# LayerNorm, ReLU and halving neighbour aggregation over an adjacency matrix, plus residual

A Trainium2 kernel in raw Bass, and a series of changes to it. Each change is traced through the code, then its result is given.

The kernel normalises `x`, multiplies the rectified rows by `weight` and keeps the result as three bf16 parts in `support`. Row tiles of `adj` become masks of 0 or 16384; for each of 32 column steps the Tensor engine updates four PSUM banks `chain[c]`, and the Scalar engine's `weigh` turns each bank into bf16 weights by writing the sum as an int16 bit pattern. Eight groups of four tiles run, chains 2 and 3 trailing chains 0 and 1 by `LAG` = 16 steps, and products gather in `acc`. The Vector engine builds masks, per-partition totals and the columns that `fuse` rewrites, and adds the results to `xb`, while Pool prepares constants and the low part of `support`. Semaphores such as `chain_ready`, `w_ready`, `fused` and `totals_t_ready` order all of it.

## The reference

~~~python
import numpy as np
import jax
import jax.numpy as jnp
def _softmax(x, axis=-1):
    return jax.nn.softmax(x, axis=axis)
def _gelu(x):
    return jax.nn.gelu(x, approximate=True)
def _silu(x):
    return jax.nn.silu(x)
def _sigmoid(x):
    return jax.nn.sigmoid(x)
def _layernorm(x, axis=-1, eps=1e-05):
    m = jnp.mean(x, axis=axis, keepdims=True)
    v = jnp.var(x, axis=axis, keepdims=True)
    return (x - m) / jnp.sqrt(v + eps)
def _scatter_add(tgt, idx, src, axis=0):
    return tgt.at[idx].add(src)
def _segment_sum(src, seg, n):
    return jax.ops.segment_sum(src, seg, n)
kernel_name = 'mk_adj_preln_d1_adj_r2_474416'
def setup_inputs(seed: int=0):
    np.random.seed(seed)
    _w = jnp.asarray
    def _rec_inputs():
        import jax
        import jax.numpy as jnp
        _gk = jax.random.key(seed)
        x = -9.806e-05 + 1 * jax.random.normal(jax.random.fold_in(_gk, 1), (4096, 64), jnp.float32)
        _a = jax.random.bernoulli(jax.random.fold_in(_gk, 2), 0.00390625, (4096, 4096))
        _af = _a.astype(jnp.float32)
        adj = _af
        return (x, adj)
    x, adj = _rec_inputs()
    def _L0_gnn_setup():
        import jax, jax.numpy as jnp
        import numpy as np
        N, D_IN, D_OUT = (4096, 64, 64)
        MAX_NEIGH = 100
        DECAY = 0.5
        key = jax.random.key(seed)
        k1, k2, k3, k4 = jax.random.split(key, 4)
        stdv = 1.0 / np.sqrt(D_OUT)
        inputs = {'input': jax.random.normal(k1, (N, D_IN), dtype=jnp.float32), 'adj': jax.random.randint(k2, (N, N), 0, 2).astype(jnp.float32), 'weight': jax.random.uniform(k3, (D_IN, D_OUT), minval=-stdv, maxval=stdv, dtype=jnp.float32), 'bias': jax.random.uniform(k4, (D_OUT,), minval=-stdv, maxval=stdv, dtype=jnp.float32)}
        return inputs
    _L0_gnn_all = _L0_gnn_setup()
    _L0_gnn_in = {k: v for k, v in _L0_gnn_all.items() if k in ('weight', 'bias')}
    del _L0_gnn_all
    return {'x': x, 'adj': adj, 'L0_gnn_weight': _L0_gnn_in['weight'], 'L0_gnn_bias': _L0_gnn_in['bias']}
def reference(x, adj, L0_gnn_weight, L0_gnn_bias):
    import jax
    import jax.numpy as jnp
    def _L0_gnn_ref(input, adj, weight, bias):
        import jax, jax.numpy as jnp
        import numpy as np
        N, D_IN, D_OUT = (4096, 64, 64)
        MAX_NEIGH = 100
        DECAY = 0.5
        support = input @ weight
        mask = (adj != 0).astype(support.dtype)
        rank = jnp.cumsum(mask, axis=1)
        deg = rank[:, -1:]
        k = jnp.minimum(deg, float(MAX_NEIGH))
        pos = rank - (deg - k)
        w = mask * jnp.where(pos > 0, DECAY ** (k - pos), 0.0)
        out = w @ support + bias
        return out
    h = jnp.maximum(_layernorm(x, axis=-1), 0.0)
    x = x + _L0_gnn_ref(h, adj, L0_gnn_weight, L0_gnn_bias)
    return x
_drawn_inputs = setup_inputs
def setup_inputs(seed=0):
    import zlib
    import numpy as np
    out = dict(_drawn_inputs(seed))
    spreads = {}
    factors = {}
    for name, (base, spread) in spreads.items():
        noise = np.random.default_rng([zlib.crc32(name.encode()), seed]).standard_normal(out[name].shape)
        drawn = base * np.exp(spread * noise) if base else spread * noise
        out[name] = jnp.asarray(drawn.astype(out[name].dtype))
    for name, factor in factors.items():
        out[name] = (out[name] * factor).astype(out[name].dtype)
    return out
~~~

## The kernel

This version passes the check below.

~~~python
import concourse.bass as bass
from concourse import mybir
from contextlib import ExitStack
def gnn_decay_kernel(nc, x, adj, weight, bias, out):
    fp32 = mybir.dt.float32
    bf16 = mybir.dt.bfloat16
    i16 = mybir.dt.int16
    ALU = mybir.AluOpType
    ACT = mybir.ActivationFunctionType
    AX = mybir.AxisListType
    N, D = x.shape
    P = 128
    T = N // P
    NT = N // P
    GT = 4
    NG = NT // GT
    NC = GT
    LAG = T // 2
    AHEAD = 5
    TURN = 8
    MAX_NEIGH = 100
    STEP = 128.0
    OWN = 128 * STEP
    FUSED = 6
    SCALE = 2.0 ** (127 - MAX_NEIGH)
    EPS = 1e-5
    LEVELS = T.bit_length() - 1
    RND = 4
    RT = T // RND
    ROUNDS = range(RND - 1, -1, -1)
    adj_t = adj.rearrange("(n q) j -> n q j", q=P)
    out_p = out.rearrange("(m k q) d -> m q k d", q=P, k=2)
    ctx = ExitStack()
    with ctx:
        def sb(name, shape, dt):
            return ctx.enter_context(nc.sbuf_tensor(name, shape, dt))
        def pb(name, shape, dt):
            return ctx.enter_context(nc.psum_tensor(name, shape, dt))
        def sem(name):
            return ctx.enter_context(nc.semaphore(name))
        adj_f = sb("adj_f", [P, GT, N], fp32)
        masks = sb("masks", [P, 2, GT, N], bf16)
        part_sums = [sb(f"part_sums{l}", [P, 2 * P, T >> (l + 1)], bf16) for l in range(LEVELS - 1)]
        totals = sb("totals", [P, 2, GT, P], bf16)
        totals_t = sb("totals_t", [P, 2, GT, P], bf16)
        w_t = sb("w_t", [P, NC, 2, P], bf16)
        support = sb("support", [P, T, 3, D], bf16)
        x_rows = sb("x_rows", [P, NT, D], fp32)
        xb = x_rows
        bias_b = sb("bias_b", [P, D], fp32)
        sum_a = sb("sum_a", [P, 2, D], fp32)
        sum_b = sb("sum_b", [P, 2, D], fp32)
        x_cols = sb("x_cols", [P, T, D], fp32)
        cen = sb("cen", [P, T, D], fp32)
        h = x_cols
        h_t = sb("h_t", [P, T // 2, P], fp32)
        rest = sb("rest", [P, T, D], fp32)
        sq = rest
        row_sum = sb("row_sum", [P, T], fp32)
        mean = sb("mean", [P, T], fp32)
        sq_sum = sb("sq_sum", [P, T], fp32)
        var_eps = sb("var_eps", [P, T], fp32)
        std, rough, newton_a, newton_b = (sb(n, [P, T], fp32) for n in ("std", "rough", "newton_a", "newton_b"))
        rstd = sb("rstd", [P, T], fp32)
        w2 = sb("w2", [P, P], fp32)
        ident_f = sb("ident_f", [P, P], fp32)
        ident = sb("ident", [P, P], bf16)
        diag_past = sb("diag_past", [P, P], bf16)
        behind = sb("behind", [P, P], bf16)
        ones = sb("ones", [P, P], bf16)
        offset = sb("offset", [P, P], bf16)
        chain = [pb(f"chain{c}", [P, 512], fp32) for c in range(NC)]
        acc = pb("acc", [P, 2, 2, 512], fp32)
        def support_ps(n):
            return (chain[2], chain[3], acc[:, 1, 0, :], acc[:, 1, 1, :])[n]
        x_loaded = sem("x_loaded")
        rows_loaded = sem("rows_loaded")
        weight_loaded = sem("weight_loaded")
        adj_loaded = [sem(f"adj_loaded{k}") for k in range(GT)]
        zeroed = sem("zeroed")
        w2_zeroed = sem("w2_zeroed")
        consts_ready = sem("consts_ready")
        ln_step = sem("ln_step")
        sum_ready = sem("sum_ready")
        mean_ready = sem("mean_ready")
        cen_ready = sem("cen_ready")
        sq_ready = sem("sq_ready")
        std_ready = sem("std_ready")
        h_ready = sem("h_ready")
        h_turned = sem("h_turned")
        h_t_ready = sem("h_t_ready")
        support_ps_ready = sem("support_ps_ready")
        high_ready = sem("high_ready")
        rest_ready = sem("rest_ready")
        low_ready = sem("low_ready")
        middle_ready = sem("middle_ready")
        mask_ready = sem("mask_ready")
        halved = sem("halved")
        fused = sem("fused")
        totals_ready = sem("totals_ready")
        totals_turned = sem("totals_turned")
        totals_t_ready = sem("totals_t_ready")
        chain_ready = [sem(f"chain_ready{c}") for c in range(NC)]
        w_ready = [sem(f"w_ready{c}") for c in range(NC)]
        pair_ready = sem("pair_ready")
        low_added = sem("low_added")
        middle_added = sem("middle_added")
        rows_done = sem("rows_done")
        stored = sem("stored")
        block = ctx.enter_context(nc.Block())
        @block.sync
        def _(sp):
            sp.dma_start(x_cols[:, :, :], x.rearrange("(p t) d -> p t d", t=T)).then_inc(x_loaded, 16)
            for k in range(GT):
                sp.dma_start(adj_f[:, k, :], adj_t[k]).then_inc(adj_loaded[k], 16)
            with sp.Fori(1, NG) as g:
                for k in range(GT):
                    sp.wait_ge(mask_ready, GT * g + (k + 1 - GT))
                    sp.dma_start(adj_f[:, k, :], adj_t[GT * g + k]).then_inc(adj_loaded[k], 16)
            with sp.Fori(0, 2 * NG) as q:
                sp.wait_ge(rows_done, q + 2)
                sp.dma_start(out_p[q], xb[:, bass.ds(2 * q, 2), :]).then_inc(stored, 16)
            sp.wait_ge(stored, 16 * 2 * NG)
        @block.gpsimd
        def _(pool):
            nc.gpsimd.memset(w2[:, :], 0.0).then_inc(w2_zeroed, 1)
            nc.gpsimd.memset(ident_f[:, :], 0.0).then_inc(zeroed, 1)
            nc.gpsimd.memset(ident[:, :], 0.0).then_inc(zeroed, 1)
            nc.gpsimd.memset(diag_past[:, :], 0.0).then_inc(zeroed, 1)
            nc.gpsimd.memset(behind[:, :], -STEP / OWN).then_inc(zeroed, 1)
            nc.gpsimd.memset(ones[:, :], 1.0).then_inc(consts_ready, 1)
            nc.gpsimd.memset(offset[:, :], -(OWN - MAX_NEIGH * STEP) / P).then_inc(consts_ready, 1)
            pool.wait_ge(zeroed, 4)
            for m, value in ((ident_f, 1.0), (ident, 1.0), (diag_past, -(OWN + STEP) / OWN)):
                nc.gpsimd.affine_select(out=m[:, :], in_=m[:, :], compare_op=ALU.not_equal, fill=value, base=0,
                                        pattern=[[-1, P]], channel_multiplier=1).then_inc(consts_ready, 1)
            nc.gpsimd.affine_select(out=behind[:, :], in_=behind[:, :], compare_op=ALU.is_gt, fill=0.0, base=0,
                                    pattern=[[-1, P]], channel_multiplier=1).then_inc(consts_ready, 1)
            pool.wait_ge(mean_ready, 1)
            nc.gpsimd.tensor_tensor(cen[:, :, :], x_cols[:, :, :], mean[:, :].unsqueeze(2).to_broadcast([P, T, D]),
                                    ALU.subtract).then_inc(cen_ready, 1)
            pool.wait_ge(ln_step, 7)
            pool.wait_ge(cen_ready, 1)
            for r in ROUNDS:
                ts = slice(r * RT, (r + 1) * RT)
                nc.gpsimd.tensor_tensor(h[:, ts, :], cen[:, ts, :],
                                        rstd[:, ts].unsqueeze(2).to_broadcast([P, RT, D]),
                                        ALU.mult).then_inc(h_ready, 1)
            for n, r in enumerate(ROUNDS):
                ts = slice(r * RT, (r + 1) * RT)
                if n < 2:
                    pool.wait_ge(middle_ready, n + 1)
                else:
                    pool.wait_ge(rest_ready, n + 1)
                    nc.gpsimd.tensor_copy(support[:, ts, 1, :], rest[:, ts, :]).then_inc(middle_ready, 1)
                    pool.wait_ge(middle_ready, n + 1)
                nc.gpsimd.tensor_tensor(support[:, ts, 2, :], rest[:, ts, :], support[:, ts, 1, :],
                                        ALU.subtract).then_inc(low_ready, 1)
            pool.wait_ge(rows_loaded, 32)
            nc.gpsimd.tensor_tensor(xb[:, :, :], x_rows[:, :, :],
                                    bias_b[:, :].unsqueeze(1).to_broadcast([P, NT, D]),
                                    ALU.add).then_inc(rows_done, 1)
        @block.scalar
        def _(act):
            act.wait_ge(w2_zeroed, 1)
            act.dma_start(w2[0:D, 0:D], weight).then_inc(weight_loaded, 16)
            act.dma_start(w2[D:2 * D, D:2 * D], weight).then_inc(weight_loaded, 16)
            act.dma_start(bias_b[:, :], bias.rearrange("(a d) -> a d", a=1).to_broadcast([P, D]))\
               .then_inc(rows_loaded, 16)
            act.wait_ge(cen_ready, 1)
            nc.scalar.activation(sq[:, :, :], cen[:, :, :], ACT.Square).then_inc(sq_ready, 1)
            act.wait_ge(ln_step, 2)
            nc.scalar.activation(std[:, :], var_eps[:, :], ACT.Sqrt).then_inc(std_ready, 1)
            def turn_h(n):
                r = ROUNDS[n]
                act.wait_ge(h_turned, n + 1)
                nc.scalar.activation(h_t[:, 4 * r:4 * r + 4, :],
                                     acc[:, 1, n % 2, :].rearrange("p (a b) -> p a b", a=4),
                                     ACT.Relu).then_inc(h_t_ready, 1)
            def high_part(n):
                r = ROUNDS[n]
                act.wait_ge(support_ps_ready, n + 1)
                nc.scalar.activation(support[:, r * RT:(r + 1) * RT, 0, :],
                                     support_ps(n).rearrange("p (t d) -> p t d", d=D),
                                     ACT.Copy, scale=SCALE).then_inc(high_ready, 1)
            def middle_part(n):
                ts = slice(ROUNDS[n] * RT, (ROUNDS[n] + 1) * RT)
                act.wait_ge(rest_ready, n + 1)
                nc.scalar.activation(support[:, ts, 1, :], rest[:, ts, :], ACT.Copy).then_inc(middle_ready, 1)
            for n in range(RND + 1):
                if n < RND:
                    turn_h(n)
                if n:
                    high_part(n - 1)
                if n == RND - 1:
                    act.dma_start(x_rows[:, :, :], x.rearrange("(n q) d -> q n d", q=P)).then_inc(rows_loaded, 16)
            def turn_out(v, i):
                b, p = i // 2 % 2, i % 2
                act.wait_ge(totals_turned, 4 * v + (i + 1))
                nc.scalar.activation(totals_t[:, b, 2 * p:2 * p + 2, :],
                                     acc[:, b, p, 6 * D:6 * D + P].bitcast(bf16).rearrange("p (k i) -> p k i", k=2),
                                     ACT.Copy).then_inc(totals_t_ready, 1)
            def weigh(c, n, slot):
                act.wait_ge(chain_ready[c], n + 1)
                nc.scalar.activation(w_t[:, c, slot, :].bitcast(i16), chain[c][:, :P],
                                     ACT.Relu).then_inc(w_ready[c], 1)
            def phase(v, i, first, last):
                for n in range(LAG):
                    if n == LAG - AHEAD + 1 and not isinstance(v, int) or (
                            n == LAG - AHEAD + 1 and isinstance(v, int) and i + 1 < 2 * NG):
                        turn_out(v, i + 1)
                    for c in range(NC):
                        m = LAG * (i - c // 2) + n
                        if not (first and c >= 2) and not (last and c < 2):
                            weigh(c, 4 * LAG * v + m, m % 2)
            turn_out(0, 0)
            middle_part(0)
            middle_part(1)
            phase(0, 0, True, False)
            for i in (1, 2, 3):
                phase(0, i, False, False)
            with act.Fori(0, NG // 2 - 2) as v:
                for i in (4, 5, 6, 7):
                    phase(v, i, False, False)
            for i in range(2 * NG - 4, 2 * NG + 1):
                phase(0, i, False, i == 2 * NG)
        @block.vector
        def _(dve):
            dve.wait_ge(x_loaded, 16)
            nc.vector.reduce_sum(row_sum[:, :], x_cols[:, :, :], AX.X).then_inc(sum_ready, 1)
            dve.wait_ge(sum_ready, 1)
            nc.vector.tensor_scalar(mean[:, :], row_sum[:, :], 1.0 / D, None, ALU.mult).then_inc(mean_ready, 1)
            def mask(v, i, h2):
                b, k, g = i // 2 % 2, i % 2 * 2 + h2, i // 2
                dve.wait_ge(adj_loaded[k], 32 * v + 16 * (g + 1))
                if g >= 2:
                    dve.wait_ge(chain_ready[k], 2 * T * v + T * (g - 1))
                nc.vector.tensor_scalar(masks[:, b, k, :], adj_f[:, k, :], 0.0, OWN,
                                        ALU.not_equal, ALU.mult).then_inc(mask_ready, 1)
            def tiles(i):
                b, p = i // 2 % 2, i % 2
                return masks[:, b, 2 * p:2 * p + 2, :].rearrange("q k (p t) -> q (k p) t", t=T)
            def halve(v, i, l):
                b, p = i // 2 % 2, i % 2
                half = T >> (l + 1)
                if l:
                    dve.wait_ge(halved, 4 * (LEVELS - 1) * v + ((LEVELS - 1) * i + l))
                    src = part_sums[l - 1]
                else:
                    dve.wait_ge(mask_ready, 8 * v + 2 * (i + 1))
                    src = tiles(i)
                if half > 1:
                    nc.vector.tensor_tensor(part_sums[l][:, :, :], src[:, :, 0:half], src[:, :, half:2 * half],
                                            ALU.add).then_inc(halved, 1)
                else:
                    nc.vector.tensor_tensor(totals[:, b, 2 * p:2 * p + 2, :].rearrange("q k p -> q (k p)"),
                                            src[:, :, 0], src[:, :, 1], ALU.add).then_inc(totals_ready, 1)
            def fuse(i):
                m = tiles(i)
                nc.vector.scalar_tensor_tensor(out=m[:, :, 0:FUSED], in0=m[:, :, 1:FUSED + 1],
                                               scalar=-(OWN + STEP) / OWN, in1=m[:, :, 0:FUSED], op0=ALU.mult,
                                               op1=ALU.add).then_inc(fused, 1)
            def combine(v, i, part):
                b, p = i // 2 % 2, i % 2
                ps = acc[:, b, p, 0:6 * D].rearrange("q (k s d) -> q k s d", k=2, s=3)
                rows = xb[:, bass.ds(8 * v + 2 * i, 2), :]
                if part == 0:
                    dve.wait_ge(pair_ready, 4 * v + (i + 1))
                    nc.vector.tensor_tensor(sum_a[:, :, :], ps[:, :, 2, :], rows, ALU.add).then_inc(low_added, 1)
                if part == 1:
                    dve.wait_ge(low_added, 4 * v + (i + 1))
                    nc.vector.tensor_tensor(sum_b[:, :, :], ps[:, :, 1, :], sum_a[:, :, :],
                                            ALU.add).then_inc(middle_added, 1)
                if part == 2:
                    dve.wait_ge(middle_added, 4 * v + (i + 1))
                    nc.vector.tensor_tensor(rows, ps[:, :, 0, :], sum_b[:, :, :], ALU.add).then_inc(rows_done, 1)
            def rest_part(n):
                ts = slice(ROUNDS[n] * RT, (ROUNDS[n] + 1) * RT)
                dve.wait_ge(high_ready, n + 1)
                nc.vector.scalar_tensor_tensor(
                    out=rest[:, ts, :], in0=support_ps(n).rearrange("p (t d) -> p t d", d=D), scalar=SCALE,
                    in1=support[:, ts, 0, :], op0=ALU.mult, op1=ALU.subtract).then_inc(rest_ready, 1)
            def rstd_rows():
                dve.wait_ge(sq_ready, 1)
                nc.vector.reduce_sum(sq_sum[:, :], sq[:, :, :], AX.X).then_inc(ln_step, 1)
                dve.wait_ge(ln_step, 1)
                nc.vector.tensor_scalar(var_eps[:, :], sq_sum[:, :], 1.0 / D, EPS, ALU.mult, ALU.add)\
                    .then_inc(ln_step, 1)
                dve.wait_ge(std_ready, 1)
                nc.vector.reciprocal(rough[:, :], std[:, :]).then_inc(ln_step, 1)
                dve.wait_ge(ln_step, 3)
                nc.vector.tensor_tensor(newton_a[:, :], rough[:, :], rough[:, :], ALU.mult).then_inc(ln_step, 1)
                dve.wait_ge(ln_step, 4)
                nc.vector.tensor_tensor(newton_b[:, :], newton_a[:, :], var_eps[:, :], ALU.mult).then_inc(ln_step, 1)
                dve.wait_ge(ln_step, 5)
                nc.vector.tensor_scalar(newton_a[:, :], newton_b[:, :], -0.5, 1.5, ALU.mult, ALU.add)\
                    .then_inc(ln_step, 1)
                dve.wait_ge(ln_step, 6)
                nc.vector.tensor_tensor(rstd[:, :], newton_a[:, :], rough[:, :], ALU.mult).then_inc(ln_step, 1)
            mask(0, 0, 0)
            rstd_rows()
            mask(0, 0, 1)
            for l in range(LEVELS):
                halve(0, 0, l)
            rest_part(0)
            rest_part(1)
            def pair(v, i):
                mask(v, i, 0)
                mask(v, i, 1)
                for l in range(LEVELS):
                    halve(v, i, l)
                    if i >= 4 and l == 1:
                        fuse(i)
                    if i >= 4 and 1 <= l <= 3:
                        combine(v, i - 4, l - 1)
            pair(0, 1)
            rest_part(2)
            rest_part(3)
            fuse(0)
            fuse(1)
            for i in (2, 3):
                pair(0, i)
                fuse(i)
            dve.wait_ge(rows_done, 1)
            with dve.Fori(0, NG // 2 - 1) as v:
                for i in (4, 5, 6, 7):
                    pair(v, i)
            for i in range(4):
                for part in range(3):
                    combine(NG // 2 - 1, i, part)
        @block.tensor
        def _(pe):
            pe.wait_ge(consts_ready, 5)
            def turn_h(n):
                pe.wait_ge(h_ready, n + 1)
                if n >= 2:
                    pe.wait_ge(h_t_ready, n - 1)
                for q in range(4):
                    t = ROUNDS[n] * RT + 2 * q
                    last = nc.tensor.transpose(acc[:, 1, n % 2, q * P:(q + 1) * P],
                                               h[:, t:t + 2, :].rearrange("p t d -> p (t d)"), ident_f[:, :])
                last.then_inc(h_turned, 1)
            def make_support(n):
                pe.wait_ge(h_t_ready, n + 1)
                for q in range(4):
                    last = nc.tensor.matmul(support_ps(n)[:, q * P:(q + 1) * P], h_t[:, 4 * ROUNDS[n] + q, :],
                                            w2[:, :], start=True, stop=True)
                last.then_inc(support_ps_ready, 1)
            pe.wait_ge(weight_loaded, 32)
            for n in range(RND + 1):
                if n < RND:
                    turn_h(n)
                if n:
                    make_support(n - 1)
            def turn_totals(u, j, p):
                q = 2 * j + p
                pe.wait_ge(totals_ready, 4 * u + (q + 1))
                if q >= 3:
                    pe.wait_ge(rows_done, 4 * u + (q - 2))
                for k in (2 * p, 2 * p + 1):
                    at = 6 * D + k % 2 * P // 2
                    last = nc.tensor.transpose(acc[:, j % 2, p, at:at + P // 2].bitcast(bf16), totals[:, j % 2, k, :],
                                               ident[:, :])
                last.then_inc(totals_turned, 1)
            def columns(b, c, s):
                return masks[:, b, c, :].rearrange("q (p t) -> q p t", t=T)[:, :, T - 1 - s]
            def count(u, j, c, s):
                b = j % 2
                if s == 0:
                    pe.wait_ge(totals_t_ready, 4 * u + (2 * j + c // 2 + 1))
                if not (isinstance(u, int) and u == 0 and j == 0 and s == 0):
                    pe.wait_ge(w_ready[c], 2 * T * u + (T * j + s))
                if s == T - FUSED:
                    pe.wait_ge(fused, 4 * u + (2 * j + c // 2 + 1))
                if s == 0:
                    nc.tensor.matmul(chain[c][:, :P], behind[:, :], totals_t[:, b, c, :],
                                     start=True, stop=False, skip_group_check=True)
                    nc.tensor.matmul(chain[c][:, :P], offset[:, :], ones[:, :],
                                     start=False, stop=False, skip_group_check=True)
                elif s < T - FUSED:
                    nc.tensor.matmul(chain[c][:, :P], columns(b, c, s - 1), diag_past[:, :],
                                     start=False, stop=False, skip_group_check=True)
                nc.tensor.matmul(chain[c][:, :P], columns(b, c, s), ident[:, :],
                                 start=False, stop=True, skip_group_check=True).then_inc(chain_ready[c], 1)
            def product(b, c, s):
                at = c % 2 * 3 * D
                mm = nc.tensor.matmul(acc[:, b, c // 2, at:at + 3 * D], w_t[:, c, s % 2, :],
                                      support[:, T - 1 - s, :, :].rearrange("p s d -> p (s d)"),
                                      start=(s == 0 and c % 2 == 0), stop=(s == T - 1), skip_group_check=True)
                if s == T - 1 and c % 2:
                    mm.then_inc(pair_ready, 1)
            def beat(u, j, c, s, first):
                count(u, j, c, s)
                if s:
                    if first and c < 2 and (s - 1) % RT == 0:
                        pe.wait_ge(low_ready, (s - 1) // RT + 1)
                    product(j % 2, c, s - 1)
                elif not first:
                    product(1 - j % 2, c, T - 1)
            def group(u, j, first, after):
                for s in range(T):
                    if s == LAG - AHEAD:
                        turn_totals(u, j, 1)
                    if s == T - AHEAD and after:
                        turn_totals(u, j + 1, 0)
                    for c in (0, 1):
                        beat(u, j, c, s, first)
                    for c in (2, 3):
                        if s >= LAG:
                            beat(u, j, c, s - LAG, first)
                        elif not first:
                            beat(u, j - 1, c, s + T - LAG, False)
            turn_totals(0, 0, 0)
            group(0, 0, True, True)
            with pe.Fori(0, NG // 2 - 1) as u:
                for j in (1, 2):
                    group(u, j, False, True)
            group(0, NG - 1, False, False)
            for c in (0, 1):
                pe.wait_ge(w_ready[c], NG * T)
                product(1, c, T - 1)
            for s in range(T - LAG, T):
                for c in (2, 3):
                    beat(0, NG - 1, c, s, False)
            for c in (2, 3):
                pe.wait_ge(w_ready[c], NG * T)
                product(1, c, T - 1)
_INS = ["x", "adj", "L0_gnn_weight", "L0_gnn_bias"]
def kernel(**inputs):
    import numpy as np
    import concourse.bacc as bacc
    from concourse import mybir as mb
    from concourse.bass_utils import run_bass_kernel_spmd
    nc = bacc.Bacc("TRN2", target_bir_lowering=False, num_devices=1)
    arrays, args = {}, []
    for name in _INS:
        a = np.ascontiguousarray(inputs[name])
        arrays[f"in_{name}"] = a
        args.append(nc.dram_tensor(f"in_{name}", a.shape, mb.dt.from_np(a.dtype), kind="ExternalInput").ap())
    shape = inputs["x"].shape
    args.append(nc.dram_tensor("out_0", shape, mb.dt.float32, kind="ExternalOutput").ap())
    gnn_decay_kernel(nc, *args)
    r = run_bass_kernel_spmd(nc, [arrays], core_ids=[0])
    return r.results[0]["out_0"]
~~~

## The check

Each version is built for the chip and then run in the instruction-level simulator with its race detector on. The run must end, and the outputs must be finite and agree with the reference within bounds. A version can fail by a data race (a PSUM bank conflict among them), a semaphore race, a deadlock, NaN or inf, wrong values, a read of memory that it has not written, or a refusal by the build. The simulator fills memory that was never written with NaN and refuses most reads of bytes that still belong to an earlier tile.

## Change 1, to the kernel above

~~~diff
--- before.py
+++ after.py
@@ -17,11 +17,10 @@
     NC = GT
     LAG = T // 2
     AHEAD = 5
-    TURN = 8
     MAX_NEIGH = 100
     STEP = 128.0
     OWN = 128 * STEP
-    FUSED = 6
+    FUSED = (4, 8)
     SCALE = 2.0 ** (127 - MAX_NEIGH)
     EPS = 1e-5
     LEVELS = T.bit_length() - 1
@@ -206,8 +205,7 @@
                                      ACT.Relu).then_inc(w_ready[c], 1)
             def phase(v, i, first, last):
                 for n in range(LAG):
-                    if n == LAG - AHEAD + 1 and not isinstance(v, int) or (
-                            n == LAG - AHEAD + 1 and isinstance(v, int) and i + 1 < 2 * NG):
+                    if n == LAG - AHEAD + 1 and i + 1 < 2 * NG:
                         turn_out(v, i + 1)
                     for c in range(NC):
                         m = LAG * (i - c // 2) + n
@@ -255,10 +253,10 @@
                 else:
                     nc.vector.tensor_tensor(totals[:, b, 2 * p:2 * p + 2, :].rearrange("q k p -> q (k p)"),
                                             src[:, :, 0], src[:, :, 1], ALU.add).then_inc(totals_ready, 1)
-            def fuse(i):
+            def fuse(i, steps):
                 m = tiles(i)
-                nc.vector.scalar_tensor_tensor(out=m[:, :, 0:FUSED], in0=m[:, :, 1:FUSED + 1],
-                                               scalar=-(OWN + STEP) / OWN, in1=m[:, :, 0:FUSED], op0=ALU.mult,
+                nc.vector.scalar_tensor_tensor(out=m[:, :, 0:steps], in0=m[:, :, 1:steps + 1],
+                                               scalar=-(OWN + STEP) / OWN, in1=m[:, :, 0:steps], op0=ALU.mult,
                                                op1=ALU.add).then_inc(fused, 1)
             def combine(v, i, part):
                 b, p = i // 2 % 2, i % 2
@@ -310,17 +308,17 @@
                 for l in range(LEVELS):
                     halve(v, i, l)
                     if i >= 4 and l == 1:
-                        fuse(i)
+                        fuse(i, FUSED[1])
                     if i >= 4 and 1 <= l <= 3:
                         combine(v, i - 4, l - 1)
             pair(0, 1)
             rest_part(2)
             rest_part(3)
-            fuse(0)
-            fuse(1)
+            fuse(0, FUSED[0])
+            fuse(1, FUSED[0])
             for i in (2, 3):
                 pair(0, i)
-                fuse(i)
+                fuse(i, FUSED[1])
             dve.wait_ge(rows_done, 1)
             with dve.Fori(0, NG // 2 - 1) as v:
                 for i in (4, 5, 6, 7):
@@ -366,18 +364,19 @@
                 return masks[:, b, c, :].rearrange("q (p t) -> q p t", t=T)[:, :, T - 1 - s]
             def count(u, j, c, s):
                 b = j % 2
+                steps = FUSED[not (isinstance(u, int) and u == 0 and j == 0)]
                 if s == 0:
                     pe.wait_ge(totals_t_ready, 4 * u + (2 * j + c // 2 + 1))
                 if not (isinstance(u, int) and u == 0 and j == 0 and s == 0):
                     pe.wait_ge(w_ready[c], 2 * T * u + (T * j + s))
-                if s == T - FUSED:
+                if s == T - steps:
                     pe.wait_ge(fused, 4 * u + (2 * j + c // 2 + 1))
                 if s == 0:
                     nc.tensor.matmul(chain[c][:, :P], behind[:, :], totals_t[:, b, c, :],
                                      start=True, stop=False, skip_group_check=True)
                     nc.tensor.matmul(chain[c][:, :P], offset[:, :], ones[:, :],
                                      start=False, stop=False, skip_group_check=True)
-                elif s < T - FUSED:
+                elif s < T - steps:
                     nc.tensor.matmul(chain[c][:, :P], columns(b, c, s - 1), diag_past[:, :],
                                      start=False, stop=False, skip_group_check=True)
                 nc.tensor.matmul(chain[c][:, :P], columns(b, c, s), ident[:, :],
~~~

The change replaces the single `FUSED` width by the pair `(4, 8)`, with 4 for `fuse(0)`, `fuse(1)` and the first group in `count`, and shortens the `turn_out` condition. Two things are to be checked: whether `steps` in `count` equals the width `fuse` applied for every chain and loop index, and whether each `fused` wait precedes the first read of a rewritten `masks` column.

`group(0, 0, True, True)` passes `u` = 0 and `j` = 0, so its beats take `FUSED[0]`, 4. Chains 0 and 1 finish there and match `fuse(0, FUSED[0])`. Chains 2 and 3 run only steps 0 to 15 there. Their steps 16 to 31 come from `beat(u, j - 1, c, s + T - LAG, False)` inside `with pe.Fori(0, NG // 2 - 1) as u`, where `u` is a loop value, not an int, so `steps` is 8. But `fuse(1, FUSED[0])` rewrote slots 0 to 3 alone.

At steps 24 to 27 `count` issues no `diag_past` matmul, while slots 7 to 4 are unfused. A neighbour in slots 8 to 5 thus leaves its 16384 in `chain[c]`. A second neighbour in that cell gives 16384 + 12800 - 128n, a bf16 exponent field of 228 - n. With n = 0 the weight is 2^101; `support` carries `SCALE` = 2^27, so the product passes the fp32 range once an unscaled support entry reaches 1.

The `fused` wait for 2 stands at step 24, ahead of the rewritten slots. Order holds; the width does not, and the sums overflow to infinity.

Verdict: it produces NaN or inf.

Result: the version produced NaN or inf.

~~~text
NonfiniteError: unnamed has 10 nonfinite elements, 0.04069010416666667%
~~~

## Change 2, to the kernel above

This one passes the check and is taken as given; a later change starts from it.

~~~diff
--- before.py
+++ after.py
@@ -17,11 +17,10 @@
     NC = GT
     LAG = T // 2
     AHEAD = 5
-    TURN = 8
     MAX_NEIGH = 100
     STEP = 128.0
     OWN = 128 * STEP
-    FUSED = 6
+    FUSED = (4, 8)
     SCALE = 2.0 ** (127 - MAX_NEIGH)
     EPS = 1e-5
     LEVELS = T.bit_length() - 1
@@ -206,8 +205,7 @@
                                      ACT.Relu).then_inc(w_ready[c], 1)
             def phase(v, i, first, last):
                 for n in range(LAG):
-                    if n == LAG - AHEAD + 1 and not isinstance(v, int) or (
-                            n == LAG - AHEAD + 1 and isinstance(v, int) and i + 1 < 2 * NG):
+                    if n == LAG - AHEAD + 1 and i + 1 < 2 * NG:
                         turn_out(v, i + 1)
                     for c in range(NC):
                         m = LAG * (i - c // 2) + n
@@ -255,10 +253,10 @@
                 else:
                     nc.vector.tensor_tensor(totals[:, b, 2 * p:2 * p + 2, :].rearrange("q k p -> q (k p)"),
                                             src[:, :, 0], src[:, :, 1], ALU.add).then_inc(totals_ready, 1)
-            def fuse(i):
+            def fuse(i, steps):
                 m = tiles(i)
-                nc.vector.scalar_tensor_tensor(out=m[:, :, 0:FUSED], in0=m[:, :, 1:FUSED + 1],
-                                               scalar=-(OWN + STEP) / OWN, in1=m[:, :, 0:FUSED], op0=ALU.mult,
+                nc.vector.scalar_tensor_tensor(out=m[:, :, 0:steps], in0=m[:, :, 1:steps + 1],
+                                               scalar=-(OWN + STEP) / OWN, in1=m[:, :, 0:steps], op0=ALU.mult,
                                                op1=ALU.add).then_inc(fused, 1)
             def combine(v, i, part):
                 b, p = i // 2 % 2, i % 2
@@ -310,17 +308,17 @@
                 for l in range(LEVELS):
                     halve(v, i, l)
                     if i >= 4 and l == 1:
-                        fuse(i)
+                        fuse(i, FUSED[1])
                     if i >= 4 and 1 <= l <= 3:
                         combine(v, i - 4, l - 1)
             pair(0, 1)
             rest_part(2)
             rest_part(3)
-            fuse(0)
-            fuse(1)
+            fuse(0, FUSED[0])
+            fuse(1, FUSED[1])
             for i in (2, 3):
                 pair(0, i)
-                fuse(i)
+                fuse(i, FUSED[1])
             dve.wait_ge(rows_done, 1)
             with dve.Fori(0, NG // 2 - 1) as v:
                 for i in (4, 5, 6, 7):
@@ -366,18 +364,19 @@
                 return masks[:, b, c, :].rearrange("q (p t) -> q p t", t=T)[:, :, T - 1 - s]
             def count(u, j, c, s):
                 b = j % 2
+                steps = FUSED[not (isinstance(u, int) and u == 0 and j == 0 and c < 2)]
                 if s == 0:
                     pe.wait_ge(totals_t_ready, 4 * u + (2 * j + c // 2 + 1))
                 if not (isinstance(u, int) and u == 0 and j == 0 and s == 0):
                     pe.wait_ge(w_ready[c], 2 * T * u + (T * j + s))
-                if s == T - FUSED:
+                if s == T - steps:
                     pe.wait_ge(fused, 4 * u + (2 * j + c // 2 + 1))
                 if s == 0:
                     nc.tensor.matmul(chain[c][:, :P], behind[:, :], totals_t[:, b, c, :],
                                      start=True, stop=False, skip_group_check=True)
                     nc.tensor.matmul(chain[c][:, :P], offset[:, :], ones[:, :],
                                      start=False, stop=False, skip_group_check=True)
-                elif s < T - FUSED:
+                elif s < T - steps:
                     nc.tensor.matmul(chain[c][:, :P], columns(b, c, s - 1), diag_past[:, :],
                                      start=False, stop=False, skip_group_check=True)
                 nc.tensor.matmul(chain[c][:, :P], columns(b, c, s), ident[:, :],
~~~

## Change 3, to the kernel above

~~~diff
--- before.py
+++ after.py
@@ -21,7 +21,7 @@
     MAX_NEIGH = 100
     STEP = 128.0
     OWN = 128 * STEP
-    FUSED = 6
+    FUSED = 8
     SCALE = 2.0 ** (127 - MAX_NEIGH)
     EPS = 1e-5
     LEVELS = T.bit_length() - 1
@@ -71,8 +71,6 @@
         offset = sb("offset", [P, P], bf16)
         chain = [pb(f"chain{c}", [P, 512], fp32) for c in range(NC)]
         acc = pb("acc", [P, 2, 2, 512], fp32)
-        def support_ps(n):
-            return (chain[2], chain[3], acc[:, 1, 0, :], acc[:, 1, 1, :])[n]
         x_loaded = sem("x_loaded")
         rows_loaded = sem("rows_loaded")
         weight_loaded = sem("weight_loaded")
@@ -148,12 +146,7 @@
                                         ALU.mult).then_inc(h_ready, 1)
             for n, r in enumerate(ROUNDS):
                 ts = slice(r * RT, (r + 1) * RT)
-                if n < 2:
-                    pool.wait_ge(middle_ready, n + 1)
-                else:
-                    pool.wait_ge(rest_ready, n + 1)
-                    nc.gpsimd.tensor_copy(support[:, ts, 1, :], rest[:, ts, :]).then_inc(middle_ready, 1)
-                    pool.wait_ge(middle_ready, n + 1)
+                pool.wait_ge(middle_ready, n + 1)
                 nc.gpsimd.tensor_tensor(support[:, ts, 2, :], rest[:, ts, :], support[:, ts, 1, :],
                                         ALU.subtract).then_inc(low_ready, 1)
             pool.wait_ge(rows_loaded, 32)
@@ -181,7 +174,7 @@
                 r = ROUNDS[n]
                 act.wait_ge(support_ps_ready, n + 1)
                 nc.scalar.activation(support[:, r * RT:(r + 1) * RT, 0, :],
-                                     support_ps(n).rearrange("p (t d) -> p t d", d=D),
+                                     chain[2 + n % 2][:, :].rearrange("p (t d) -> p t d", d=D),
                                      ACT.Copy, scale=SCALE).then_inc(high_ready, 1)
             def middle_part(n):
                 ts = slice(ROUNDS[n] * RT, (ROUNDS[n] + 1) * RT)
@@ -206,8 +199,7 @@
                                      ACT.Relu).then_inc(w_ready[c], 1)
             def phase(v, i, first, last):
                 for n in range(LAG):
-                    if n == LAG - AHEAD + 1 and not isinstance(v, int) or (
-                            n == LAG - AHEAD + 1 and isinstance(v, int) and i + 1 < 2 * NG):
+                    if n == LAG - AHEAD + 1 and i + 1 < 2 * NG:
                         turn_out(v, i + 1)
                     for c in range(NC):
                         m = LAG * (i - c // 2) + n
@@ -260,6 +252,12 @@
                 nc.vector.scalar_tensor_tensor(out=m[:, :, 0:FUSED], in0=m[:, :, 1:FUSED + 1],
                                                scalar=-(OWN + STEP) / OWN, in1=m[:, :, 0:FUSED], op0=ALU.mult,
                                                op1=ALU.add).then_inc(fused, 1)
+            def turn_out(v, i):
+                b, p = i // 2 % 2, i % 2
+                dve.wait_ge(totals_turned, 4 * v + (i + 1))
+                nc.vector.tensor_copy(totals_t[:, b, 2 * p:2 * p + 2, :],
+                                      acc[:, b, p, 6 * D:6 * D + P].bitcast(bf16).rearrange("p (k i) -> p k i", k=2))\
+                    .then_inc(totals_t_ready, 1)
             def combine(v, i, part):
                 b, p = i // 2 % 2, i % 2
                 ps = acc[:, b, p, 0:6 * D].rearrange("q (k s d) -> q k s d", k=2, s=3)
@@ -278,7 +276,7 @@
                 ts = slice(ROUNDS[n] * RT, (ROUNDS[n] + 1) * RT)
                 dve.wait_ge(high_ready, n + 1)
                 nc.vector.scalar_tensor_tensor(
-                    out=rest[:, ts, :], in0=support_ps(n).rearrange("p (t d) -> p t d", d=D), scalar=SCALE,
+                    out=rest[:, ts, :], in0=chain[2 + n % 2][:, :].rearrange("p (t d) -> p t d", d=D), scalar=SCALE,
                     in1=support[:, ts, 0, :], op0=ALU.mult, op1=ALU.subtract).then_inc(rest_ready, 1)
             def rstd_rows():
                 dve.wait_ge(sq_ready, 1)
@@ -304,6 +302,10 @@
                 halve(0, 0, l)
             rest_part(0)
             rest_part(1)
+            turn_out(0, 0)
+            rest_part(2)
+            rest_part(3)
+            fuse(0)
             def pair(v, i):
                 mask(v, i, 0)
                 mask(v, i, 1)
@@ -313,14 +315,11 @@
                         fuse(i)
                     if i >= 4 and 1 <= l <= 3:
                         combine(v, i - 4, l - 1)
-            pair(0, 1)
-            rest_part(2)
-            rest_part(3)
-            fuse(0)
-            fuse(1)
-            for i in (2, 3):
+                turn_out(v, i)
+                if i < 4:
+                    fuse(i)
+            for i in (1, 2, 3):
                 pair(0, i)
-                fuse(i)
             dve.wait_ge(rows_done, 1)
             with dve.Fori(0, NG // 2 - 1) as v:
                 for i in (4, 5, 6, 7):
@@ -342,8 +341,10 @@
                 last.then_inc(h_turned, 1)
             def make_support(n):
                 pe.wait_ge(h_t_ready, n + 1)
+                if n >= 2:
+                    pe.wait_ge(rest_ready, n - 1)
                 for q in range(4):
-                    last = nc.tensor.matmul(support_ps(n)[:, q * P:(q + 1) * P], h_t[:, 4 * ROUNDS[n] + q, :],
+                    last = nc.tensor.matmul(chain[2 + n % 2][:, q * P:(q + 1) * P], h_t[:, 4 * ROUNDS[n] + q, :],
                                             w2[:, :], start=True, stop=True)
                 last.then_inc(support_ps_ready, 1)
             pe.wait_ge(weight_loaded, 32)
@@ -403,6 +404,8 @@
                         turn_totals(u, j, 1)
                     if s == T - AHEAD and after:
                         turn_totals(u, j + 1, 0)
+                    if s == LAG and first:
+                        pe.wait_ge(rest_ready, RND)
                     for c in (0, 1):
                         beat(u, j, c, s, first)
                     for c in (2, 3):
~~~

The change sets `FUSED` to 8, keeps all support rounds in `chain[2]` and `chain[3]`, drops the Pool copy into `support`, and adds a Vector `turn_out`. Two things are to be checked: whether `middle_ready` reaches every count the Pool loop waits for, and whether each `totals_t` slice has one writer and `totals_t_ready` one increment per turn.

Pool now waits for `middle_ready` 1, 2, 3 and 4. The increments left are those of `middle_part(0)` and `middle_part(1)`, two in all. The third wait never ends, `low_ready` stops at 2, and the Tensor engine would stick at step 17 of group 0, which asks for `low_ready` 3.

The Scalar engine still calls `turn_out(0, 0)` before `middle_part(0)`; the Vector engine now calls its own after `rest_part(1)`. Both wait for `totals_turned` 1, read `acc[:, 0, 0, 384:512]`, write `totals_t[:, 0, 0:2, :]` and raise `totals_t_ready`. The Scalar engine learns of Vector work through `make_support(3)`, which waited for `rest_ready` 2; that covers `rest_part(1)`, not the copy behind it.

So the slice has two writers, two increments per turn, and two engines reading one PSUM bank unordered. The PSUM page of the Trainium skill counts two reads on one bank and quadrant as a collision. Neither read waits for a `count` or for `low_ready`, so the conflict is met before the stalled Pool can stop the run.

Verdict: it fails with a data race.

Result: the version failed with a data race.

~~~text
PsumBankConflict: PSUM bank conflict (core 0): Activation READ(acc) and the earlier DVE READ(acc) both use PSUM bank 4, partitions 0-31, and nothing orders them: the earlier instruction is DVE instruction #19 and engine Activation is only synchronized with DVE instructions through #18. Two engines may not access one 2048-byte PSUM bank within the same 32-partition quadrant at the same time, reads included and whether or not their bytes overlap (here partitions 0-127 on DVE and 0-127 on Activation): the bank is one single-ported RAM per partition and the hardware does not arbitrate. On trn2 the NEFF runs to completion and NRT reports TRAINIUM_NC_ERROR_TYPE_PSUM_COLLISION (NRT_EXEC_COMPLETED_WITH_ERR, code 1004), a colliding read can return corrupted data and a colliding Activation or DVE write is mostly dropped; measured for every pairing of a PE write, an Activation read or write and a DVE read or write in one block, clean across quadrants and across banks. Order the two with a semaphore wait, or put them on different banks. (neuron-cc's scheduler fences such pairs, in a pass concourse does not run; Tile serializes the accesses to each PSUM bank.)
[cut]
~~~

## Change 4, to the kernel above

~~~diff
--- before.py
+++ after.py
@@ -342,8 +342,10 @@
                 last.then_inc(h_turned, 1)
             def make_support(n):
                 pe.wait_ge(h_t_ready, n + 1)
+                if n >= 2:
+                    pe.wait_ge(rest_ready, n - 1)
                 for q in range(4):
-                    last = nc.tensor.matmul(support_ps(n)[:, q * P:(q + 1) * P], h_t[:, 4 * ROUNDS[n] + q, :],
+                    last = nc.tensor.matmul(chain[2 + n % 2][:, q * P:(q + 1) * P], h_t[:, 4 * ROUNDS[n] + q, :],
                                             w2[:, :], start=True, stop=True)
                 last.then_inc(support_ps_ready, 1)
             pe.wait_ge(weight_loaded, 32)
@@ -403,6 +405,8 @@
                         turn_totals(u, j, 1)
                     if s == T - AHEAD and after:
                         turn_totals(u, j + 1, 0)
+                    if s == LAG and first:
+                        pe.wait_ge(rest_ready, RND)
                     for c in (0, 1):
                         beat(u, j, c, s, first)
                     for c in (2, 3):
~~~

The change makes `make_support` write `chain[2 + n % 2]` in every round and adds two Tensor engine waits on `rest_ready`. Two things are to be checked: whether `high_part` and `rest_part` read the PSUM bank that `make_support` writes in each round, and whether every `rest_ready` count awaited is reachable without a cycle of waits.

`make_support` writes `chain[2]`, `chain[3]`, `chain[2]`, `chain[3]` for rounds 0 to 3. `high_part` and `rest_part` still read `support_ps(n)`: `chain[2]`, `chain[3]`, `acc[:, 1, 0, :]`, `acc[:, 1, 1, :]`. Rounds 0 and 1 agree. In round 2 the last writer of `acc[:, 1, 0, :]` is `turn_h(2)`, which put four 128-column transposes of `h` there; `turn_h(3)` likewise filled `acc[:, 1, 1, :]`.

So for `ROUNDS[2]` = 1 and `ROUNDS[3]` = 0, slots 0 to 15 of `support` receive transposed, unrectified normalised rows, scaled by `SCALE`, in place of their product with `weight`. The bytes are written and finite, and `support_ps_ready` 3 and 4 follow those transposes on the Tensor engine, so the reads are ordered. Half of `support` is simply the wrong matrix.

The new waits ask for `rest_ready` 1, 2 and 4. `rest_part(0)` needs `high_ready` 1, which needs `make_support(0)`, issued earlier; `rest_part(1)` needs `make_support(1)`. `rest_part(3)` needs `high_ready` 4 and no `count`, so step 16 passes. The waits close no circle, and every output row that sums those slots is wrong.

Verdict: it gives wrong values.

Result: the version gave wrong values.

~~~text
output 0 (4096, 64): relative error 7.667e-01 (under 2e-2 is asked for); farthest at (3998, 20): -4.10966157913208 for 0.8570011854171753
~~~

## Change 5, to the kernel above

~~~diff
--- before.py
+++ after.py
@@ -21,7 +21,7 @@
     MAX_NEIGH = 100
     STEP = 128.0
     OWN = 128 * STEP
-    FUSED = 6
+    FUSED = 8
     SCALE = 2.0 ** (127 - MAX_NEIGH)
     EPS = 1e-5
     LEVELS = T.bit_length() - 1
~~~

The change raises `FUSED` from 6 to 8, so `fuse` rewrites two more columns per tile and `count` skips `diag_past` for two more steps. Two things are to be checked: whether every `masks` column that `count` reads before its `fused` wait lies outside the range `fuse` writes, and whether that wait, now at step 24, is always satisfied without a cycle.

`fuse` writes `m[:, :, 0:8]` and reads up to slot 8. `columns` takes slot `T - 1 - s`, so the written slots belong to steps 31 to 24. Before the wait at `s == T - FUSED`, step 24, `count` reads slots 31 to 8, and `diag_past` takes `columns(b, c, s - 1)` only for steps below 24, slots 9 and up. All lie outside the written range. At step 24 slot 7 already holds the reset of slot 8, exactly the `diag_past` term now skipped. The values 16384, -16512 and -128 all fit bf16's eight significant bits.

`fuse` must also follow `halve` level 0, which reads all 32 slots; level 1 waits for `halved` 4i + 1 before `fuse(i)` is issued.

Step 24 of group j waits for `fused` 2j + 1 or 2j + 2, at most 16, and there are 16 `fuse` calls. For groups 2 and up the Vector engine needs chain counts of group j - 2 and `pair_ready` for pairs up to 2j - 4, all issued by the Tensor engine before group j starts. `fuse(0)` to `fuse(3)` need no `count`. No circle forms.

Verdict: it passes the check.

Result: the version passed the check.

## Change 6, to the kernel above

~~~diff
--- before.py
+++ after.py
@@ -187,43 +187,32 @@
                 ts = slice(ROUNDS[n] * RT, (ROUNDS[n] + 1) * RT)
                 act.wait_ge(rest_ready, n + 1)
                 nc.scalar.activation(support[:, ts, 1, :], rest[:, ts, :], ACT.Copy).then_inc(middle_ready, 1)
-            for n in range(RND + 1):
+            for n in range(RND + 2):
                 if n < RND:
                     turn_h(n)
-                if n:
+                if 1 <= n <= RND:
                     high_part(n - 1)
+                if n >= 2:
+                    middle_part(n - 2)
                 if n == RND - 1:
                     act.dma_start(x_rows[:, :, :], x.rearrange("(n q) d -> q n d", q=P)).then_inc(rows_loaded, 16)
-            def turn_out(v, i):
-                b, p = i // 2 % 2, i % 2
-                act.wait_ge(totals_turned, 4 * v + (i + 1))
-                nc.scalar.activation(totals_t[:, b, 2 * p:2 * p + 2, :],
-                                     acc[:, b, p, 6 * D:6 * D + P].bitcast(bf16).rearrange("p (k i) -> p k i", k=2),
-                                     ACT.Copy).then_inc(totals_t_ready, 1)
             def weigh(c, n, slot):
                 act.wait_ge(chain_ready[c], n + 1)
                 nc.scalar.activation(w_t[:, c, slot, :].bitcast(i16), chain[c][:, :P],
                                      ACT.Relu).then_inc(w_ready[c], 1)
-            def phase(v, i, first, last):
-                for n in range(LAG):
-                    if n == LAG - AHEAD + 1 and not isinstance(v, int) or (
-                            n == LAG - AHEAD + 1 and isinstance(v, int) and i + 1 < 2 * NG):
-                        turn_out(v, i + 1)
+            STEPS = NG * T
+            START = LAG + TURN
+            for n in range(START):
+                for c in range(NC):
+                    if n >= LAG * (c // 2):
+                        weigh(c, n - LAG * (c // 2), n % 2)
+            with act.Fori(0, (STEPS - START) // TURN) as u:
+                for n in range(TURN):
                     for c in range(NC):
-                        m = LAG * (i - c // 2) + n
-                        if not (first and c >= 2) and not (last and c < 2):
-                            weigh(c, 4 * LAG * v + m, m % 2)
-            turn_out(0, 0)
-            middle_part(0)
-            middle_part(1)
-            phase(0, 0, True, False)
-            for i in (1, 2, 3):
-                phase(0, i, False, False)
-            with act.Fori(0, NG // 2 - 2) as v:
-                for i in (4, 5, 6, 7):
-                    phase(v, i, False, False)
-            for i in range(2 * NG - 4, 2 * NG + 1):
-                phase(0, i, False, i == 2 * NG)
+                        weigh(c, TURN * u + (START + n - LAG * (c // 2)), n % 2)
+            for n in range(STEPS, STEPS + LAG):
+                for c in (2, 3):
+                    weigh(c, n - LAG, n % 2)
         @block.vector
         def _(dve):
             dve.wait_ge(x_loaded, 16)
~~~

The change runs `middle_part` for all four rounds on the Scalar engine, removes its `turn_out`, and rewrites the `weigh` schedule as a loop over `TURN` steps. Two things are to be checked: whether some engine still fills `totals_t` and raises `totals_t_ready`, and whether `support[:, ts, 1, :]` has one writer and `middle_ready` one increment per round.

The deleted `turn_out` filled `totals_t` and held `then_inc(totals_t_ready, 1)`. `count` at step 0 waits for `totals_t_ready` 1, which now stays 0, so the Tensor engine stops at its first `count`. By then it has issued all four `make_support` rounds, so `high_ready` still reaches 4 and the Vector engine goes on through `pair(0, 1)` to `rest_part(2)` and `rest_part(3)`.

In round 2 `ts` is slots 8 to 15. `middle_part(2)` on the Scalar engine waits for `rest_ready` 3 and writes `support[:, ts, 1, :]`. Pool's untouched branch for `n` of 2 also waits for `rest_ready` 3 and issues `tensor_copy` to the same bytes. Pool's last news of the Scalar engine's copies is `middle_ready` 2, which covers `middle_part(1)`; `rest_ready` 3 carries nothing past `high_part(2)`, which is issued before `middle_part(1)`. Nothing orders the two writes.

The round has two writers and two increments, so `middle_ready` 3 no longer shows that both copies are finished when Pool subtracts. The stalled Tensor engine is a second fault, a deadlock; since these two writes do not depend on any `count`, the race is met while other engines still run.

Verdict: it fails with a data race.

Result: the version failed with a data race.

~~~text
RaceCondition: Single-core race (core 0)
WRITE(support) without proper synchronization with prior op WRITE(support) which is Activation instruction #17, but this WRITE is only synchronized with Activation instructions through #14.
Prior Instruction I-200 : ACT Activation wait:S[rest_ready]>=3 out=[dt.bfloat16@support_set+1600:[[6144, 128], [192, 8], [1, 64]]] in=[dt.float32@rest_set+512:[[2048, 128], [1, 512]], 0, 1, 0] func=ActivationFunctionType.Copy  update:S[middle_ready]++1
Current Instruction I-159 :  PL TensorCopy wait:S[rest_ready]>=3 out=[dt.bfloat16@support_set+1600:[[6144, 128], [192, 8], [1, 64]]] in=[dt.float32@rest_set+512:[[2048, 128], [1, 512]]]  update:S[middle_ready]++1
~~~

## Change 7, to the kernel above

~~~diff
--- before.py
+++ after.py
@@ -260,6 +260,12 @@
                 nc.vector.scalar_tensor_tensor(out=m[:, :, 0:FUSED], in0=m[:, :, 1:FUSED + 1],
                                                scalar=-(OWN + STEP) / OWN, in1=m[:, :, 0:FUSED], op0=ALU.mult,
                                                op1=ALU.add).then_inc(fused, 1)
+            def turn_out(v, i):
+                b, p = i // 2 % 2, i % 2
+                dve.wait_ge(totals_turned, 4 * v + (i + 1))
+                nc.vector.tensor_copy(totals_t[:, b, 2 * p:2 * p + 2, :],
+                                      acc[:, b, p, 6 * D:6 * D + P].bitcast(bf16).rearrange("p (k i) -> p k i", k=2))\
+                    .then_inc(totals_t_ready, 1)
             def combine(v, i, part):
                 b, p = i // 2 % 2, i % 2
                 ps = acc[:, b, p, 0:6 * D].rearrange("q (k s d) -> q k s d", k=2, s=3)
@@ -278,7 +284,7 @@
                 ts = slice(ROUNDS[n] * RT, (ROUNDS[n] + 1) * RT)
                 dve.wait_ge(high_ready, n + 1)
                 nc.vector.scalar_tensor_tensor(
-                    out=rest[:, ts, :], in0=support_ps(n).rearrange("p (t d) -> p t d", d=D), scalar=SCALE,
+                    out=rest[:, ts, :], in0=chain[2 + n % 2][:, :].rearrange("p (t d) -> p t d", d=D), scalar=SCALE,
                     in1=support[:, ts, 0, :], op0=ALU.mult, op1=ALU.subtract).then_inc(rest_ready, 1)
             def rstd_rows():
                 dve.wait_ge(sq_ready, 1)
~~~

The change defines a Vector `turn_out` and makes `rest_part` read `chain[2 + n % 2]` instead of `support_ps(n)`. Two things are to be checked: whether `rest_part` reads the bank that `make_support` filled in each round, and whether `count` is held from overwriting `chain[2]` and `chain[3]` until `rest_part` has read them.

`make_support` and `high_part` use `support_ps(n)`: `chain[2]`, `chain[3]`, `acc[:, 1, 0, :]`, `acc[:, 1, 1, :]`. `rest_part` now reads `chain[2]`, `chain[3]`, `chain[2]`, `chain[3]`. Rounds 0 and 1 agree; in round 2 the Vector engine subtracts round 2's high part from whatever `chain[2]` holds. That alone spoils the values, but values are compared only at the end.

`rest_part(2)` is the Vector instruction straight after `pair(0, 1)`. On the Tensor engine, step 16 of group 0 issues `count` for chain 2, step 0, into `chain[2]`, behind a wait for `totals_t_ready` 2. That count goes back through `turn_out(0, 1)` and `turn_totals` to `totals_ready` 2, the last `halve` of `pair(0, 1)`, one instruction short of `rest_part(2)`. The `low_ready` 2 wait at step 9 covers `rest_part(1)`; the wait for 3 stands at step 17, one step too late.

A Tensor write and a Vector read of one PSUM bank are therefore unordered, a collision under the bank rule of the Trainium skill's PSUM page. The uncalled Vector `turn_out` emits nothing.

Verdict: it fails with a data race.

Result: the version failed with a data race.

~~~text
PsumBankConflict: PSUM bank conflict (core 0): PE WRITE(chain2) and the earlier DVE READ(chain2) both use PSUM bank 2, partitions 0-31, and nothing orders them: the earlier instruction is DVE instruction #26 and engine PE is only synchronized with DVE instructions through #25. Two engines may not access one 2048-byte PSUM bank within the same 32-partition quadrant at the same time, reads included and whether or not their bytes overlap (here partitions 0-127 on DVE and 0-127 on PE): the bank is one single-ported RAM per partition and the hardware does not arbitrate. On trn2 the NEFF runs to completion and NRT reports TRAINIUM_NC_ERROR_TYPE_PSUM_COLLISION (NRT_EXEC_COMPLETED_WITH_ERR, code 1004), a colliding read can return corrupted data and a colliding Activation or DVE write is mostly dropped; measured for every pairing of a PE write, an Activation read or write and a DVE read or write in one block, clean across quadrants and across banks. Order the two with a semaphore wait, or put them on different banks. (neuron-cc's scheduler fences such pairs, in a pass concourse does not run; Tile serializes the accesses to each PSUM bank.)
[cut]
~~~

## Change 8, on top of change 2

~~~diff
--- before.py
+++ after.py
@@ -364,7 +364,7 @@
                 return masks[:, b, c, :].rearrange("q (p t) -> q p t", t=T)[:, :, T - 1 - s]
             def count(u, j, c, s):
                 b = j % 2
-                steps = FUSED[not (isinstance(u, int) and u == 0 and j == 0 and c < 2)]
+                steps = FUSED[not (isinstance(u, int) and u == 0 and j == 0)]
                 if s == 0:
                     pe.wait_ge(totals_t_ready, 4 * u + (2 * j + c // 2 + 1))
                 if not (isinstance(u, int) and u == 0 and j == 0 and s == 0):
~~~

The change drops `c < 2` from the expression in `count` that selects `steps`, so all four chains use one test on `u` and `j`. Two things are to be checked: whether chains 2 and 3 of group 0 still use the width of `fuse(1, FUSED[1])` at their late steps, and whether their `fused` wait is still issued before fused columns are read.

In the version it starts from, `c < 2` separates chains only when `u` is the int 0 and `j` is 0. That pair occurs in `group(0, 0, True, True)` alone; the other int calls pass `j` of 6 or 7. There chains 2 and 3 run `beat(u, j, c, s - LAG, first)` for `s` of 16 to 31, so their steps are 0 to 15. `steps` drops from 8 to 4 for them, and the two tests in `count`, `s == T - steps` and `s < T - steps`, compare 0 to 15 with 28 instead of 24. Both thresholds lie above 15, so each step issues the same matmuls.

Steps 16 to 31 come from `beat(u, j - 1, c, s + T - LAG, False)` with `j` = 1 inside `pe.Fori`. There `u` is a loop value, `isinstance(u, int)` is false, and `steps` is 8, the width of `fuse(1, FUSED[1])`.

The `fused` wait for 2 is issued at step 24 of that stretch. `fuse(1, FUSED[1])` writes slots 0 to 7, which are steps 31 to 24; steps up to 23 read slots 8 and up. The wait stands ahead of every rewritten column.

Verdict: it passes the check.

Result: the version passed the check.
